# A change to a kernel

A Trainium2 kernel in Tile for eight cores. Each change is traced through the code before it is run; then its result is given, and at the end why.

## The inputs

From the reference program:

~~~python
kernel_name = 'mk_metaformer_d1_conv_nhwc768_r2_ca2980'
~~~

The reference program's inputs, by name, type and shape, before any split over the cores:

~~~text
x: bfloat16 [1, 48, 48, 384]
L0_conv_qkv_w: bfloat16 [384, 1152]
L0_conv_qkv_b: bfloat16 [1152]
L0_conv_proj_w: bfloat16 [384, 384]
L0_conv_proj_b: bfloat16 [384]
L0_conv_rel_pos_h: bfloat16 [95, 32]
L0_conv_rel_pos_w: bfloat16 [95, 32]
L0_ffn_Wg: bfloat16 [384, 8]
L0_ffn_bg: bfloat16 [8]
L0_ffn_W1: bfloat16 [8, 384, 1536]
L0_ffn_b1: bfloat16 [8, 1536]
L0_ffn_W2: bfloat16 [8, 1536, 384]
L0_ffn_b2: bfloat16 [8, 384]
~~~

## The kernel

This version passes the check below.

~~~python
from contextlib import ExitStack
import concourse.bass as bass
from concourse import mybir
from concourse.kernels.custom_comms.mesh import (
    tile_mesh_allgather_device,
    tile_mesh_alltoall_device,
)
BF = mybir.dt.bfloat16
F32 = mybir.dt.float32
F16 = mybir.dt.float16
I32 = mybir.dt.int32
U32 = mybir.dt.uint32
ACTF = mybir.ActivationFunctionType
ALU = mybir.AluOpType
AX = mybir.AxisListType
GROUPS = [list(range(8))]
SCALE = 32 ** -0.5
SHIFT = 40.0
NT = 288
NSLOT = 576
HEADS = [2, 0, 1]
LMIN, LMAX = 1e-25, 1e30
def input_shard_spec():
    return {}
def kernel(tc, ins, outs):
    nc = tc.nc
    x = ins["x"].rearrange("b h w c -> (b h w) c")
    out = outs[0].rearrange("b h w c -> (b h w) c")
    qkv_w, qkv_b = ins["L0_conv_qkv_w"], ins["L0_conv_qkv_b"]
    proj_w, proj_b = ins["L0_conv_proj_w"], ins["L0_conv_proj_b"]
    rph, rpw = ins["L0_conv_rel_pos_h"], ins["L0_conv_rel_pos_w"]
    Wg, bg = ins["L0_ffn_Wg"], ins["L0_ffn_bg"]
    W1, b1, W2, b2 = ins["L0_ffn_W1"], ins["L0_ffn_b1"], ins["L0_ffn_W2"], ins["L0_ffn_b2"]
    pid = nc.sync.partition_id()
    hf = pid % 2
    g = pid // 2
    PE, ACT, DVE, POOL = (mybir.EngineType.PE, mybir.EngineType.Activation, mybir.EngineType.DVE,
                          mybir.EngineType.Pool)
    es = ExitStack()
    with es:
        const = es.enter_context(tc.sbuf_pool(name="const", bufs=1))
        early = es.enter_context(tc.sbuf_pool(name="early", bufs=1))
        wts = es.enter_context(tc.sbuf_pool(name="wts", bufs=1))
        es_c = ExitStack()
        attc = es_c.enter_context(tc.sbuf_pool(name="attc", bufs=1))
        stat = es_c.enter_context(tc.sbuf_pool(name="stat", bufs=3))
        ppool = es_c.enter_context(tc.sbuf_pool(name="ppool", bufs=3))
        es_r = ExitStack()
        pre = es_r.enter_context(tc.sbuf_pool(name="pre", bufs=1, side="right"))
        es_p, es_q = ExitStack(), ExitStack()
        prep = es_p.enter_context(tc.psum_pool(name="prep", bufs=1))
        relw_in = pre.tile([95, 3, 32], BF, name="relw_in")
        relA_in = pre.tile([47, 3, 32], BF, name="relA_in")
        relB_in = pre.tile([47, 3, 32], BF, name="relB_in")
        nc.scalar.dma_start(out=relw_in[:], in_=rpw[:, :].unsqueeze(1).broadcast_to([95, 3, 32]))
        nc.scalar.dma_start(out=relA_in[:], in_=rph[24:71, :].unsqueeze(1).broadcast_to([47, 3, 32]))
        xt = [pre.tile([128, 3, 384], BF, name=f"xt{b}") for b in range(6)]
        wqkv = pre.tile([128, 3, 3, 96], BF, name="wqkv")
        qb = pre.tile([96, 1], BF, name="qb")
        def load_own(c):
            nc.sync.dma_start(
                out=xt[c][:], in_=x[bass.ds(hf * 1152 + c * 384, 384), :].rearrange("(b p) c -> p b c", p=128))
        def load_w(t):
            nc.sync.dma_start(
                out=wqkv[:, :, t, :],
                in_=qkv_w[:, bass.ds(g * 96 + t * 384, 96)].rearrange("(n p) f -> p n f", p=128))
        load_own(0)
        nc.sync.dma_start(out=relB_in[:], in_=rph[bass.ds(hf * 48, 47), :].unsqueeze(1).broadcast_to([47, 3, 32]))
        load_own(1)
        load_w(0)
        nc.sync.dma_start(out=qb[:], in_=qkv_b[bass.ds(g * 96, 96)].unsqueeze(1))
        load_own(2)
        load_w(1)
        load_w(2)
        for c in range(3):
            nc.sync.dma_start(
                out=xt[3 + c][:],
                in_=x[bass.ds(1152 - hf * 1152 + c * 384, 384), :].rearrange("(b p) c -> p b c", p=128))
        wp = early.tile([96, 4, 384], BF, name="wp")
        nc.sync.dma_start(out=wp[:], in_=proj_w.rearrange("(g d) f -> d g f", d=96))
        bv = early.tile([96, 4], BF, name="bv")
        with nc.allow_non_contiguous_dma(reason="tiny"):
            nc.sync.dma_start(out=bv[:], in_=qkv_b[768:1152].rearrange("(g d) -> d g", d=96))
        pb = early.tile([1, 384], BF, name="pb")
        nc.sync.dma_start(out=pb[:], in_=proj_b[:].unsqueeze(0))
        wgt = early.tile([128, 3, 8], BF, name="wgt")
        nc.sync.dma_start(out=wgt[:], in_=Wg.rearrange("(n p) e -> p n e", p=128))
        bgt = early.tile([96, 8], BF, name="bgt")
        nc.sync.dma_start(out=bgt[:], in_=bg[:].partition_broadcast(96))
        b1in = early.tile([96, 128], BF, name="b1in")
        nc.sync.dma_start(out=b1in[:], in_=b1.rearrange("e (n p) -> (e n) p", p=128))
        b2in = early.tile([24, 128], BF, name="b2in")
        nc.sync.dma_start(out=b2in[:], in_=b2.rearrange("e (n p) -> (e n) p", p=128))
        xloc = early.tile([96, 3, 384], BF, name="xloc")
        xv = x.rearrange("(hf t q s j) c -> q hf s j t c", hf=2, t=3, q=3, s=8, j=16)
        for qq in range(3):
            for h2 in range(2):
                p0 = qq * 32 + h2 * 16
                nc.sync.dma_start(out=xloc[p0:p0 + 16, :, :],
                                  in_=xv[qq, h2, bass.ds(pid, 1), :, :, :].rearrange("s j t c -> (s j) t c"))
        w1t, w2t = {}, {}
        def load_expert(e, pool):
            t1 = pool.tile([128, 3, 1536], BF, name=f"w1_{e}")
            nc.sync.dma_start(out=t1[:], in_=W1[e].rearrange("(n p) f -> p n f", p=128))
            t2 = pool.tile([128, 12, 384], BF, name=f"w2_{e}")
            nc.sync.dma_start(out=t2[:], in_=W2[e].rearrange("(n p) f -> p n f", p=128))
            w1t[e] = t1
            w2t[e] = t2
        for e in range(5):
            load_expert(e, wts)
        identf = const.tile([128, 128], F32, name="identf")
        ident = const.tile([128, 128], BF, name="ident")
        identh = const.tile([128, 128], F16, name="identh")
        nhalf = const.tile([128, 9], F32, name="nhalf")
        jrev = pre.tile([95, 95], BF, name="jrev")
        zer = attc.tile([128, 297], BF, name="zer")
        junk = pre.tile([128, 512], BF, name="junk")
        relT = pre.tile([96, 24, 96], BF, name="relT")
        relW = pre.tile([96, 48, 96], BF, name="relW")
        kaug = attc.tile([128, 3, 2304], F16, name="kaug")
        qaug = attc.tile([128, 3, 1152], F16, name="qaug")
        vaug = attc.tile([128, 18, 3, 33], F16, name="vaug")
        attn = attc.tile([128, 9, 96], F16, name="attn")
        okt = attc.tile([128, 3, 9], BF, name="okt")
        xT = pre.tile([128, 3, 2304], F16, name="xT")
        qst = pre.tile([96, 1152], F16, name="qst")
        kst = pre.tile([64, 2304], F16, name="kst")
        ones = early.tile([128, 128], BF, name="ones")
        upper = early.tile([96, 96], BF, name="upper")
        iota576 = early.tile([96, NSLOT], F16, name="iota576")
        iota8 = early.tile([96, 8], F32, name="iota8")
        b1T = early.tile([128, 96], F32, name="b1T")
        b2T = early.tile([128, 24], F32, name="b2T")
        xres = early.tile([96, 3, 384], F32, name="xres")
        wgc = early.tile([128, 3, 8], F32, name="wgc")
        wgh = early.tile([128, 2, 3, 8], BF, name="wgh")
        wpgf = early.tile([96, 4, 8], F32, name="wpgf")
        wpg = early.tile([96, 4, 2, 8], F16, name="wpg")
        xg = early.tile([96, 3, 8], F32, name="xg")
        recv = early.tile([128, 9, 96], F16, name="recv")
        def windows(a, n, w):
            return bass.AP(a.tensor, a.offset, [a.ap[0], [1, n], [1, w]])
        lnst = {}
        def ln_stats(c):
            mv = stat.tile([128, 3, 2], F32, name="mv")
            st = stat.tile([128, 3, 6], F32, name="st")
            for k in range(3):
                nc.vector.bn_stats(out=st[:, k, :], in_=xt[c][:, k, :])
            for k in range(3):
                nc.vector.bn_aggr(out=mv[:, k, :], in_=st[:, k, :])
            rs = stat.tile([128, 3], F32, name="rs")
            nc.gpsimd.tensor_scalar(rs[:], mv[:, :, 1], 1e-6, None, op0=ALU.add)
            nc.gpsimd.tensor_tensor(out=rs[:], in0=rs[:], in1=nhalf[:, 0:3], op=ALU.pow)
            lnst[c] = (mv, rs)
        def ln_norm(c):
            mv, rs = lnst[c]
            xn = pre.tile([128, 3, 384], F16, name="xn", bufs=3)
            for k in range(3):
                nc.vector.tensor_scalar(xn[:, k, :], xt[c][:, k, :], mv[:, k, 0:1], rs[:, k:k + 1],
                                  op0=ALU.subtract, op1=ALU.mult)
            lnst[c] = xn
        def k_mms(ps, c):
            for n in range(3):
                nc.tensor.matmul(ps, wqkv[:, n, 1, :], xT[:, n, c * 384:(c + 1) * 384], start=n == 0, stop=n == 2)
        def v_mms(ps, c):
            for k in range(3):
                kb = 3 * c + k
                for n in range(3):
                    nc.tensor.matmul(ps[:, k, :], xT[:, n, kb * 128:(kb + 1) * 128], wqkv[:, n, 2, :], start=n == 0, stop=n == 2)
        def k_evac(ps, c):
            nc.vector.tensor_scalar(kaug[96:128, 2, c * 384:(c + 1) * 384], ps[64:96, :], SCALE, None, op0=ALU.mult)
            nc.vector.tensor_scalar(kst[:, c * 384:(c + 1) * 384], ps[0:64, :], SCALE, None, op0=ALU.mult)
            for hh in range(2):
                nc.gpsimd.tensor_copy(kaug[96:128, hh, c * 384:(c + 1) * 384], kst[32 * hh:32 * hh + 32, c * 384:(c + 1) * 384])
        def v_evac(ps, c):
            nc.vector.tensor_copy(vaug[:, 3 * c:3 * c + 3, :, 0:32], ps.rearrange("p k (h d) -> p k h d", h=3))
        qv = qaug[:, :, :].rearrange("p h (i w) -> p w h i", w=48)
        qs = qst[:, :].rearrange("p (i w) -> p w i", w=48)
        def relh_mms(pss, col, i0, n):
            for i in range(i0, i0 + n):
                for hh in pss:
                    r = slice(32 * hh, 32 * hh + 32)
                    nc.tensor.matmul(pss[hh][0:96, col + (i - i0) * 48:col + (i - i0 + 1) * 48], relT[r, 23 - i, :],
                                     qst[r, 48 * i:48 * i + 48], start=True, stop=True)
        def relw_mms(pss, col, w0, n):
            for w in range(w0, w0 + n):
                for hh in pss:
                    r = slice(32 * hh, 32 * hh + 32)
                    nc.tensor.matmul(pss[hh][0:96, col + (w - w0) * 24:col + (w - w0 + 1) * 24], relW[r, 47 - w, :],
                                     qs[r, w, :], start=True, stop=True)
        def relw_evac(ps, hh, w0, n):
            nc.vector.tensor_tensor(out=qv[0:96, w0:w0 + n, hh, :], in0=ps[:, 0:24 * n].rearrange("p (w i) -> p w i", i=24),
                                    in1=qv[0:96, w0:w0 + n, hh, :], op=ALU.add)
        with tc.manual_schedule(engines={PE, ACT, DVE, POOL}):
            nc.gpsimd.memset(identf[:], 1.0)
            nc.gpsimd.affine_select(out=identf[:], in_=identf[:], pattern=[[-1, 128]], compare_op=ALU.is_equal,
                                    fill=0.0, base=0, channel_multiplier=1)
            nc.gpsimd.memset(jrev[:], 1.0)
            nc.gpsimd.affine_select(out=jrev[:], in_=jrev[:], pattern=[[1, 95]], compare_op=ALU.is_equal,
                                    fill=0.0, base=-94, channel_multiplier=1)
            nc.gpsimd.memset(nhalf[:], -0.5)
            nc.gpsimd.memset(relT[:, :, 48:96], 0.0)
            nc.gpsimd.memset(relW[:, :, 0:48], 0.0)
            nc.gpsimd.memset(vaug[:, :, :, 32:33], 1.0)
            nc.vector.memset(junk[:], 0.5)
            nc.vector.memset(zer[:], 0.0)
            nc.vector.tensor_copy(ident[:], identf[:])
            nc.vector.tensor_copy(identh[:], identf[:])
            nc.vector.tensor_tensor(
                out=kaug[0:96, 2, :].rearrange("p (a b) -> p a b", a=48),
                in0=ident[0:96, 0:48].unsqueeze(2).broadcast_to([96, 48, 48]),
                in1=ident[0:96, 48:96].unsqueeze(1).broadcast_to([96, 48, 48]), op=ALU.add)
            turn = [0]
            def bank(dt=F32, at=None):
                if at is None:
                    at = turn[0] % 7
                    turn[0] += 1
                return prep.tile([128, 512 if dt == F32 else 1024], dt, name="bk", tag=f"bk{at}")
            warm = prep.tile([128, 512], F32, name="warm", tag="bk7")
            def keep_warm(n):
                for _ in range(n):
                    nc.tensor.matmul(warm[:], junk[:, 0:128], junk[:], start=True, stop=True)
            keep_warm(5)
            pr = bank(BF)
            nc.tensor.transpose(pr[0:96, 0:95], relw_in[:].rearrange("p a b -> p (a b)"), jrev[:])
            nc.tensor.transpose(pr[0:96, 96:143], relA_in[:].rearrange("p a b -> p (a b)"), jrev[0:47, 48:95])
            nc.scalar.copy(relW[:, :, 48:96], windows(pr[0:96, 0:1], 48, 48))
            nc.scalar.copy(relT[:, :, 0:24], windows(pr[0:96, 96:97], 24, 24))
            keep_warm(6)
            pr2 = bank(BF)
            nc.tensor.transpose(pr2[0:96, 0:47], relB_in[:].rearrange("p a b -> p (a b)"), jrev[0:47, 48:95])
            nc.scalar.copy(relT[:, :, 24:48], windows(pr2[0:96, 0:1], 24, 24))
            keep_warm(13)
            def st_tr(c):
                xn = lnst[c]
                for cb in range(3):
                    ps = bank(F16)
                    for k in range(3):
                        nc.tensor.transpose(ps[:, k * 128:(k + 1) * 128], xn[:, k, cb * 128:(cb + 1) * 128], identh[:])
                    (nc.scalar.copy if c < 2 else nc.vector.tensor_copy)(xT[:, cb, c * 384:(c + 1) * 384], ps[:, 0:384])
            def q_mm(c):
                cs = slice(c * 384, (c + 1) * 384)
                ps = bank()
                for n in range(3):
                    nc.tensor.matmul(ps[0:96, 0:384], wqkv[:, n, 0, :], xT[:, n, cs], start=n == 0, stop=n == 2)
                nc.scalar.activation(out=qst[:, cs], in_=ps[0:96, 0:384], func=ACTF.Identity, bias=qb[:, :])
                nc.scalar.activation(out=qaug[96:128, 2, cs], in_=ps[64:96, 0:384], func=ACTF.Identity, bias=qb[64:96, :])
                for hh in range(2):
                    nc.gpsimd.tensor_copy(qaug[96:128, hh, cs], qst[32 * hh:32 * hh + 32, cs])
            def k_mm(c):
                pk = bank()
                k_mms(pk[0:96, 0:384], c)
                k_evac(pk[:, 0:384], c)
            def st_v(c):
                ps = bank()
                v_mms(ps[:, 0:288].rearrange("p (k f) -> p k f", k=3), c)
                nc.scalar.copy(vaug[:, 3 * c:3 * c + 3, :, 0:32], ps[:, 0:288].rearrange("p (k h d) -> p k h d", k=3, h=3))
            ln_stats(0)
            ln_stats(1)
            ln_norm(0)
            ln_stats(2)
            st_tr(0)
            ln_norm(1)
            keep_warm(2)
            q_mm(0)
            ln_norm(2)
            keep_warm(2)
            st_tr(1)
            keep_warm(2)
            q_mm(1)
            k_mm(0)
            keep_warm(2)
            st_tr(2)
            keep_warm(2)
            q_mm(2)
            st_v(0)
            ln_stats(3)
            def rel_h(ps, hh, i0, n):
                nc.scalar.copy(qaug[0:96, hh, 48 * i0:48 * (i0 + n)], ps[0:96, 0:48 * n])
            ra = {2: bank(at=0), 0: bank(at=3), 1: bank(at=4)}
            relh_mms(ra, 0, 0, 10)
            rb = {2: bank(at=1), 0: bank(at=5), 1: bank(at=6)}
            relh_mms(rb, 0, 10, 10)
            c2 = {2: bank(at=2)}
            relh_mms(c2, 0, 20, 4)
            relw_mms(c2, 192, 42, 6)
            for hh in HEADS:
                rel_h(ra[hh], hh, 0, 10)
            for hh in HEADS:
                rel_h(rb[hh], hh, 10, 10)
            rel_h(c2[2], 2, 20, 4)
            wa = {2: bank(at=0), 0: bank(at=3), 1: bank(at=4)}
            relw_mms(wa, 0, 0, 21)
            wb = {2: bank(at=1), 0: bank(at=5), 1: bank(at=6)}
            relw_mms(wb, 0, 21, 21)
            c01 = {0: bank(at=2), 1: bank(at=7)}
            relh_mms(c01, 0, 20, 4)
            relw_mms(c01, 192, 42, 6)
            rel_h(c01[0], 0, 20, 4)
            rel_h(c01[1], 1, 20, 4)
            relw_evac(c2[2][0:96, 192:], 2, 42, 6)
            for hh in HEADS:
                relw_evac(wa[hh][0:96, :], hh, 0, 21)
            for hh in HEADS:
                relw_evac(wb[hh][0:96, :], hh, 21, 21)
            relw_evac(c01[0][0:96, 192:], 0, 42, 6)
            relw_evac(c01[1][0:96, 192:], 1, 42, 6)
            for hh in range(2):
                nc.gpsimd.tensor_copy(kaug[0:96, hh, :], kaug[0:96, 2, :])
            nc.gpsimd.memset(ones[:], 1.0)
            nc.gpsimd.affine_select(out=upper[:], in_=ones[0:96, 0:96], pattern=[[1, 96]], compare_op=ALU.is_gt, fill=0.0,
                                    base=0, channel_multiplier=-1)
            nc.gpsimd.iota(iota576[:], [[1, NSLOT]], base=0, channel_multiplier=0, allow_small_or_imprecise_dtypes=True)
            nc.gpsimd.iota(iota8[:], [[1, 8]], base=0, channel_multiplier=0, allow_small_or_imprecise_dtypes=True)
            es_p.close()
            spool = es_q.enter_context(tc.psum_pool(name="spool", bufs=3, reuse_waits="tile"))
            misc = es_q.enter_context(tc.psum_pool(name="misc", bufs=1, reuse_waits="tile"))
            todo = []
            def t_tr(c, cb):
                xn = lnst[c]
                ps = misc.tile([128, 3, 128], F16, name="mtr", tag="m")
                for k in range(3):
                    nc.tensor.transpose(ps[:, k, :], xn[:, k, cb * 128:(cb + 1) * 128], identh[:])
                nc.vector.tensor_copy(xT[:, cb, c * 384:(c + 1) * 384], ps[:].rearrange("p a b -> p (a b)"))
            def t_k(c):
                ps = misc.tile([128, 384], F32, name="mk", tag="m")
                k_mms(ps[0:96, :], c)
                k_evac(ps[:], c)
            def t_v(c):
                ps = misc.tile([128, 3, 96], F32, name="mvv", tag="m")
                v_mms(ps[:], c)
                v_evac(ps[:], c)
            todo += [lambda: t_v(1), lambda: t_k(2), lambda: (t_v(2), ln_stats(4))]
            for c in range(3, 6):
                for cb in range(3):
                    todo.append(lambda c=c, cb=cb: t_tr(c, cb))
                if c < 5:
                    todo[-1] = lambda c=c: (t_tr(c, 2), ln_norm(c + 1))
                todo.append(lambda c=c: t_k(c))
                todo.append(lambda c=c: t_v(c))
                if c < 4:
                    todo[-1] = lambda c=c: (t_v(c), ln_stats(c + 2))
            def p_b():
                ps = misc.tile([128, 128], BF, name="mb", tag="m")
                nc.tensor.transpose(ps[:, 0:96], b1in[:], ident[0:96, 0:96])
                nc.tensor.transpose(ps[:, 96:120], b2in[:], ident[0:24, 0:24])
                nc.vector.tensor_copy(b1T[:], ps[:, 0:96])
                nc.vector.tensor_copy(b2T[:], ps[:, 96:120])
            wgf = attc.tile([128, 3, 8], F32, name="wgf")
            cmean = attc.tile([128, 128], F32, name="cmean")
            def p_wg():
                nc.gpsimd.memset(cmean[:], 1.0 / 384.0)
                nc.vector.tensor_copy(wgf[:], wgt[:])
            def p_wg2():
                ps = misc.tile([128, 8], F32, name="mg", tag="m")
                for n in range(3):
                    nc.tensor.matmul(ps[:], cmean[:], wgf[:, n, :], start=n == 0, stop=n == 2)
                nc.vector.tensor_tensor(out=wgc[:], in0=wgf[:], in1=ps[:].unsqueeze(1).broadcast_to([128, 3, 8]), op=ALU.subtract)
                nc.vector.tensor_copy(wgh[:, 0, :, :], wgc[:])
                nc.vector.tensor_tensor(out=wgh[:, 1, :, :], in0=wgc[:], in1=wgh[:, 0, :, :], op=ALU.subtract)
            def p_xres():
                ps = misc.tile([96, 384], F32, name="mpb", tag="m")
                for gg in range(4):
                    nc.tensor.matmul(ps[:], bv[:, gg:gg + 1].broadcast_to([96, 96]), wp[:, gg, :], start=gg == 0, stop=False)
                nc.tensor.matmul(ps[:], ones[0:1, 0:96], pb[:], start=False, stop=True)
                for T in range(3):
                    nc.vector.tensor_tensor(out=xres[:, T, :], in0=ps[:], in1=xloc[:, T, :], op=ALU.add)
            wpTs, xrTs = {}, {}
            def p_wpg(gg):
                wpT = attc.tile([128, 3, 96], BF, name="wpT")
                ps = misc.tile([128, 3, 96], BF, name="mwt", tag="m")
                for n in range(3):
                    nc.tensor.transpose(ps[:, n, :], wp[:, gg, n * 128:(n + 1) * 128], ident[0:96, 0:96])
                nc.vector.tensor_copy(wpT[:], ps[:])
                wpTs[gg] = wpT
            def p_wpg2(gg):
                wpT = wpTs[gg]
                ps = misc.tile([96, 2, 8], F32, name="mwg", tag="m")
                for n in range(3):
                    nc.tensor.matmul(ps[:], wpT[:, n, :], wgh[:, :, n, :], start=n == 0, stop=n == 2)
                nc.vector.tensor_copy(wpgf[:, gg, :], ps[:, 0, :])
                nc.vector.tensor_tensor(out=wpgf[:, gg, :], in0=wpgf[:, gg, :], in1=ps[:, 1, :], op=ALU.add)
                nc.vector.tensor_copy(wpg[:, gg, 0, :], wpgf[:, gg, :])
                nc.vector.tensor_tensor(out=wpg[:, gg, 1, :], in0=wpgf[:, gg, :], in1=wpg[:, gg, 0, :], op=ALU.subtract)
            def p_xT(T):
                xrT = attc.tile([128, 3, 96], F32, name="xrT")
                ps = misc.tile([128, 3, 96], F32, name="mxt", tag="m")
                for n in range(3):
                    nc.tensor.transpose(ps[:, n, :], xres[:, T, n * 128:(n + 1) * 128], identf[0:96, 0:96])
                nc.vector.tensor_copy(xrT[:], ps[:])
                xrTs[T] = xrT
            def p_xT2(T):
                xrT = xrTs[T]
                pg = misc.tile([96, 8], F32, name="mxg", tag="m")
                for n in range(3):
                    nc.tensor.matmul(pg[:], xrT[:, n, :], wgc[:, n, :], start=n == 0, stop=n == 2)
                nc.vector.tensor_copy(xg[:, T, :], pg[:])
            posts = [p_b, p_wg, p_wg2, p_xres]
            for gg in range(4):
                posts += [lambda gg=gg: p_wpg(gg), lambda gg=gg: p_wpg2(gg)]
            for T in range(3):
                posts += [lambda T=T: p_xT(T), lambda T=T: p_xT2(T)]
            units = [(hh, kb, q) for hh in HEADS for kb in range(18) for q in range(9)]
            tiles = [units[u0:u0 + 8] for u0 in range(0, len(units), 8)]
            accs, sps = {}, {}
            def s_tile(ti):
                us = tiles[ti]
                sp = spool.tile([128, 1024], F32, name="sp")
                sps[ti] = sp
                i = 0
                while i < len(us):
                    hh, kb, q = us[i]
                    j = i
                    while j < len(us) and us[j][:2] == (hh, kb) and j // 4 == i // 4:
                        j += 1
                    nc.tensor.matmul(sp[:, i * 128:j * 128], kaug[:, hh, kb * 128:(kb + 1) * 128],
                                     qaug[:, hh, q * 128:(q + j - i) * 128], start=True, stop=True)
                    i = j
            s_tile(0)
            t_k(1)
            ln_norm(3)
            s_tile(1)
            for ti, us in enumerate(tiles):
                n = len(us) * 128
                pt = ppool.tile([128, 1024], BF, name="pt")
                nc.scalar.activation(out=pt[:, 0:n], in_=sps.pop(ti)[:, 0:n], func=ACTF.Exp, bias=-SHIFT)
                if ti + 2 < len(tiles):
                    s_tile(ti + 2)
                for _ in range(2 if ti in (0, 1, 4, 7) else 1):
                    if todo:
                        todo.pop(0)()
                        if not todo:
                            es_r.close()
                            late = es.enter_context(tc.sbuf_pool(name="late", bufs=1, side="right"))
                            for e in (5, 6, 7):
                                load_expert(e, late)
                    elif posts and ti >= 20 and ti % 2 == 0:
                        posts.pop(0)()
                for i, (hh, kb, q) in enumerate(us):
                    if kb == 0 and q == 0:
                        accs[hh] = misc.tile([128, 9, 33], F32, name="acc", bufs=1)
                        nc.tensor.matmul(accs[hh][:].rearrange("p a b -> p (a b)"), ident[:], zer[:], start=True, stop=False,
                                         skip_group_check=True)
                    nc.tensor.matmul(accs[hh][:, q, :], pt[:, i * 128:(i + 1) * 128], vaug[:, kb, hh, :], start=False,
                                     stop=kb == 17 and q == 8, skip_group_check=True)
                    if kb == 17 and q == 8:
                        rl = stat.tile([128, 9], F32, name="rl")
                        nc.vector.reciprocal(rl[:], accs[hh][:, :, 32])
                        nc.vector.tensor_tensor(out=attn[:, :, 32 * hh:32 * hh + 32], in0=accs[hh][:, :, 0:32],
                                                in1=rl[:].unsqueeze(2).broadcast_to([128, 9, 32]), op=ALU.mult)
                        nc.vector.tensor_scalar(okt[:, hh, :], accs[hh][:, :, 32], LMIN, None, op0=ALU.is_ge)
                        nc.vector.scalar_tensor_tensor(out=okt[:, hh, :], in0=accs[hh][:, :, 32], scalar=LMAX,
                                                       in1=okt[:, hh, :], op0=ALU.is_le, op1=ALU.mult)
            while posts:
                posts.pop(0)()
            pok = misc.tile([1, 27], F32, name="pok", tag="m")
            nc.tensor.matmul(pok[:], ones[:, 0:1], okt[:].rearrange("p a b -> p (a b)"), start=True, stop=True)
            bad = attc.tile([1, 1], I32, name="bad")
            tot = attc.tile([1, 1], F32, name="tot")
            nc.vector.tensor_reduce(out=tot[:], in_=pok[:], axis=AX.X, op=ALU.add)
            nc.vector.tensor_scalar(bad[:], tot[:], 128.0 * 27.0, None, op0=ALU.not_equal)
        es_q.close()
        flag = nc.values_load(bad[0:1, 0:1], engines=[PE, ACT, DVE, POOL, mybir.EngineType.SP], min_val=0, max_val=1,
                              skip_runtime_bounds_check_because="the flag is 0 or 1")
        with tc.If(flag, preferred_fallthrough_block=False):
            with tc.psum_pool(name="fs", bufs=1) as fs, tc.psum_pool(name="ft", bufs=1) as ft, \
                    tc.sbuf_pool(name="fb", bufs=1) as fb:
                for hh in range(3):
                    for q in range(9):
                        srow = fs.tile([128, 2304], F32, name="srow")
                        for k0 in range(0, 2304, 512):
                            w = min(512, 2304 - k0)
                            nc.tensor.matmul(srow[:, k0:k0 + w], qaug[:, hh, q * 128:(q + 1) * 128], kaug[:, hh, k0:k0 + w],
                                             start=True, stop=True)
                        nm = fb.tile([128, 2], F32, name="nm")
                        nc.vector.reduce_max(out=nm[:, 0:1], in_=srow[:], axis=AX.X)
                        nc.vector.tensor_scalar(nm[:, 0:1], nm[:, 0:1], -1.0, None, op0=ALU.mult)
                        prow = fb.tile([128, 2304], F16, name="prow")
                        nc.scalar.activation(out=prow[:], in_=srow[:], func=ACTF.Exp, bias=nm[:, 0:1])
                        pv = ft.tile([128, 33], F32, name="pv")
                        for kb in range(18):
                            ptp = ft.tile([128, 128], F16, name="ptp")
                            nc.tensor.transpose(ptp[:], prow[:, kb * 128:(kb + 1) * 128], identh[:])
                            pts = fb.tile([128, 128], F16, name="pts", bufs=2)
                            nc.vector.tensor_copy(pts[:], ptp[:])
                            nc.tensor.matmul(pv[:], pts[:], vaug[:, kb, hh, :], start=kb == 0, stop=kb == 17)
                        nc.vector.reciprocal(nm[:, 1:2], pv[:, 32:33])
                        nc.vector.tensor_scalar(attn[:, q, 32 * hh:32 * hh + 32], pv[:, 0:32], nm[:, 1:2], None, op0=ALU.mult)
        tile_mesh_alltoall_device(tc, recv[:].rearrange("p a b -> p (a b)"), attn[:].rearrange("p a b -> p (a b)"),
                                  "R (S j) f -> S (R j) f", replica_groups=GROUPS)
        es_c.close()
        mo = es.enter_context(tc.sbuf_pool(name="mo", bufs=1))
        x2 = mo.tile([96, 3, 384], F32, name="x2")
        xs = mo.tile([128, 3, NSLOT + NT], BF, name="xs")
        nc.gpsimd.memset(xs[:, :, NSLOT:], 0.0)
        y = mo.tile([128, 3, NSLOT + NT], F16, name="y")
        gt = mo.tile([128, 5, 288], F16, name="gt")
        yes = [mo.tile([128, 3, NT], F16, name=f"ye{k}") for k in range(2)]
        for t in yes:
            nc.gpsimd.memset(t[:], 0.0)
        mv2 = mo.tile([96, 3, 2], F32, name="mv2")
        rs2 = mo.tile([96, 3], F32, name="rs2")
        lg = mo.tile([96, 3, 8], F32, name="lg")
        mx = mo.tile([96, 3, 8], F32, name="mx")
        mi = mo.tile([96, 3, 8], U32, name="mi")
        mif = mo.tile([96, 3, 2], F32, name="mif")
        cnt = mo.tile([1, 16], I32, name="cnt")
        pos = mo.tile([96, 3, 2], F32, name="pos")
        gv = mo.tile([96, 3, 2], F32, name="gv")
        ex = mo.tile([96, 3, 8], F32, name="ex")
        sm = mo.tile([96, 3], F32, name="sm")
        es_t = ExitStack()
        rt = es_t.enter_context(tc.sbuf_pool(name="rt", bufs=1))
        aT = rt.tile([96, 4, 288], F16, name="aT")
        xnb = rt.tile([96, 3, 384], BF, name="xnb")
        s1 = rt.tile([96, 3, NSLOT], F16, name="s1")
        s2 = rt.tile([96, 3, NSLOT], BF, name="s2")
        with tc.psum_pool(name="pp", bufs=2) as pp:
            for T in range(3):
                pa = pp.tile([96, 3, 128], F16, name="pa", tag="b", bufs=3)
                for k in range(3):
                    nc.tensor.transpose(pa[:, k, :], recv[:, 3 * T + k, :], identh[:])
                dst = aT[:, :, 96 * T:96 * T + 96].rearrange("p g (q j) -> p q g j", q=3)
                src = pa[:].rearrange("p q (g j) -> p q g j", g=4)
                if T == 1:
                    nc.scalar.copy(dst, src)
                else:
                    nc.vector.tensor_copy(dst, src)
            plg = pp.tile([96, 3, 8], F32, name="plg", tag="c", bufs=1)
            for T in range(3):
                pj = pp.tile([96, 384], F32, name="pj", tag="a")
                for gg in range(4):
                    nc.tensor.matmul(pj[:], aT[:, gg, 96 * T:96 * T + 96], wp[:, gg, :], start=gg == 0, stop=gg == 3)
                for gg in range(4):
                    for k in range(2):
                        nc.tensor.matmul(plg[:, T, :], aT[:, gg, 96 * T:96 * T + 96], wpg[:, gg, k, :], start=gg + k == 0,
                                         stop=gg == 3 and k == 1)
                nc.vector.tensor_tensor(out=x2[:, T, :], in0=pj[:], in1=xres[:, T, :], op=ALU.add)
                st2 = mo.tile([96, 6], F32, name="st2", bufs=2)
                nc.vector.bn_stats(out=st2[:], in_=x2[:, T, :])
                nc.vector.bn_aggr(out=mv2[:, T, :], in_=st2[:])
            nc.gpsimd.tensor_scalar(rs2[:], mv2[:, :, 1], 1e-5, None, op0=ALU.add)
            nc.gpsimd.tensor_tensor(out=rs2[:], in0=rs2[:], in1=nhalf[0:96, 0:3], op=ALU.pow)
            nc.vector.tensor_tensor(out=lg[:], in0=plg[:], in1=xg[:], op=ALU.add)
            nc.vector.tensor_tensor(out=lg[:], in0=lg[:], in1=rs2[:].unsqueeze(2).broadcast_to([96, 3, 8]), op=ALU.mult)
            nc.vector.tensor_tensor(out=lg[:], in0=lg[:], in1=bgt[:].unsqueeze(1).broadcast_to([96, 3, 8]), op=ALU.add)
            for T in range(3):
                nc.vector.max(out=mx[:, T, :], in_=lg[:, T, :])
                nc.vector.max_index(out=mi[:, T, :], in_max=mx[:, T, :], in_values=lg[:, T, :])
            nc.vector.tensor_copy(mif[:], mi[:, :, 0:2])
            oh = rt.tile([96, 3, 2, 8], BF, name="oh")
            gtm = rt.tile([96, 3, 2, 8], BF, name="gtm")
            sel = rt.tile([96, 3, 16], BF, name="sel")
            io = iota8[:].unsqueeze(1).unsqueeze(1).broadcast_to([96, 3, 2, 8])
            ix = mif[:].unsqueeze(3).broadcast_to([96, 3, 2, 8])
            nc.vector.tensor_tensor(out=oh[:], in0=io, in1=ix, op=ALU.is_equal)
            nc.vector.tensor_tensor(out=gtm[:], in0=io, in1=ix, op=ALU.is_gt)
            nc.vector.tensor_tensor(out=sel[:, :, 0:8], in0=oh[:, :, 0, :], in1=oh[:, :, 1, :], op=ALU.add)
            nc.vector.tensor_tensor(out=sel[:, :, 8:16], in0=gtm[:, :, 0, :], in1=gtm[:, :, 1, :], op=ALU.add)
            ppos = pp.tile([96, 3, 8], F32, name="ppos", tag="d", bufs=1)
            for T in range(3):
                ops = [(upper[:], sel[:, T, 0:8])] + [(ones[0:96, 0:96], sel[:, t, 0:8]) for t in range(T)] + \
                      [(ones[0:96, 0:96], sel[:, t, 8:16]) for t in range(3)]
                for i, (l, r) in enumerate(ops):
                    nc.tensor.matmul(ppos[:, T, :], l, r, start=i == 0, stop=i == len(ops) - 1)
            pcnt = pp.tile([128, 16], F32, name="pcnt", tag="c", bufs=1)
            for T in range(3):
                nc.tensor.matmul(pcnt[:], ones[0:96, :], sel[:, T, :], start=T == 0, stop=T == 2)
            pm = rt.tile([96, 3, 2, 8], F32, name="pm")
            nc.vector.tensor_tensor(out=pm[:], in0=ppos[:].unsqueeze(2).broadcast_to([96, 3, 2, 8]), in1=oh[:], op=ALU.mult)
            nc.vector.tensor_reduce(out=pos[:], in_=pm[:], axis=AX.X, op=ALU.add)
            nc.vector.tensor_scalar(cnt[:, 0:8], pcnt[0:1, 0:8], 1.0, None, op0=ALU.max)
            nc.vector.tensor_copy(cnt[:, 8:16], pcnt[0:1, 8:16])
            for T in range(3):
                nc.vector.tensor_scalar(xnb[:, T, :], x2[:, T, :], mv2[:, T, 0:1], rs2[:, T:T + 1], op0=ALU.subtract, op1=ALU.mult)
            for T in range(3):
                nc.vector.tensor_scalar(s1[:, T, :], iota576[:], pos[:, T, 0:1], None, op0=ALU.is_equal)
                nc.vector.scalar_tensor_tensor(out=s2[:, T, :], in0=iota576[:], scalar=pos[:, T, 1:2], in1=s1[:, T, :],
                                               op0=ALU.is_equal, op1=ALU.add)
            nc.vector.tensor_tensor(out=ex[:], in0=mx[:], in1=mx[:, :, 0:1].broadcast_to([96, 3, 8]), op=ALU.subtract)
            nc.scalar.activation(out=ex[:], in_=ex[:], func=ACTF.Exp)
            nc.vector.tensor_reduce(out=sm[:], in_=ex[:], axis=AX.X, op=ALU.add)
            nc.vector.reciprocal(sm[:], sm[:])
            nc.vector.tensor_tensor(out=gv[:], in0=ex[:, :, 0:2], in1=sm[:].unsqueeze(2).broadcast_to([96, 3, 2]), op=ALU.mult)
            for half in range(2):
                for cb in range(3):
                    pgx = pp.tile([128, 288], F32, name="pgx", tag="b", bufs=3)
                    for T in range(3):
                        nc.tensor.matmul(pgx[:], xnb[:, T, cb * 128:(cb + 1) * 128], s2[:, T, half * 288:(half + 1) * 288],
                                         start=T == 0, stop=T == 2)
                    if (half + cb) % 2 == 0:
                        nc.vector.tensor_copy(xs[:, cb, half * 288:(half + 1) * 288], pgx[:])
                    else:
                        nc.scalar.copy(xs[:, cb, half * 288:(half + 1) * 288], pgx[:])
            for T in range(3):
                g2 = rt.tile([96, NSLOT], F16, name="g2", bufs=2)
                nc.vector.tensor_scalar(s1[:, T, :], iota576[:], pos[:, T, 0:1], gv[:, T, 0:1], op0=ALU.is_equal, op1=ALU.mult)
                nc.vector.tensor_scalar(g2[:], iota576[:], pos[:, T, 1:2], gv[:, T, 1:2], op0=ALU.is_equal, op1=ALU.mult)
                nc.vector.tensor_tensor(out=s1[:, T, :], in0=s1[:, T, :], in1=g2[:], op=ALU.add)
                pgt = pp.tile([128, 5, 96], F16, name="pgt", tag="a")
                for sb in range(5):
                    w = min(128, NSLOT - sb * 128)
                    nc.tensor.transpose(pgt[0:w, sb, :], s1[:, T, sb * 128:sb * 128 + w], identh[0:96, 0:96])
                nc.vector.tensor_copy(gt[:, 0:4, T * 96:(T + 1) * 96], pgt[:, 0:4, :])
                nc.vector.tensor_copy(gt[0:64, 4, T * 96:(T + 1) * 96], pgt[0:64, 4, :])
        es_t.close()
        skip = "counts of 288 tokens over 8 experts are in range by construction"
        es_h = ExitStack()
        hpool = es_h.enter_context(tc.sbuf_pool(name="hpool", bufs=2))
        with tc.psum_pool(name="fp", bufs=4) as fp, tc.psum_pool(name="fq", bufs=1) as fq:
            hts, regs, xes = {}, {}, {}
            def prep(p):
                n = nc.values_load(cnt[0:1, p:p + 1], engines=[PE, ACT, DVE], min_val=1, max_val=NT,
                                   skip_runtime_bounds_check_because=skip)
                off = nc.values_load(cnt[0:1, 8 + p:9 + p], engines=[DVE], min_val=0, max_val=NSLOT,
                                     skip_runtime_bounds_check_because=skip)
                if p == 0:
                    xes[p] = xs
                else:
                    xes[p] = hpool.tile([128, 3, NT], BF, name="xe")
                    nc.vector.tensor_copy(xes[p][:], xs[:, :, bass.ds(off, NT)])
                sr = []
                for eng in (nc.tensor, nc.scalar, nc.vector):
                    r = eng.shape_register(p)
                    eng.move_shape([r], [[(1, n)]])
                    sr.append(r)
                regs[p] = (off, sr)
                hts[p] = hpool.tile([128, 12, NT], BF, name="ht")
            def f1(p, fb):
                off, sr = regs[p]
                e = p
                ps = fp.tile([128, NT], F32, name="f1")
                for cb in range(3):
                    nc.tensor.matmul(ps[:].shape_from_register(sr[0]), w1t[e][:, cb, fb * 128:(fb + 1) * 128],
                                     xes[p][:, cb, 0:NT].shape_from_register(sr[0]), start=cb == 0, stop=cb == 2)
                nc.scalar.activation(out=hts[p][:, fb, :].shape_from_register(sr[1]), in_=ps[:].shape_from_register(sr[1]),
                                     func=ACTF.Gelu, bias=b1T[:, e * 12 + fb:e * 12 + fb + 1])
            def f2(p, fb, yps):
                off, sr = regs[p]
                e = p
                for cb in range(3):
                    nc.tensor.matmul(yps[cb][:].shape_from_register(sr[0]), w2t[e][:, fb, cb * 128:(cb + 1) * 128],
                                     hts[p][:, fb, :].shape_from_register(sr[0]), start=fb == 0, stop=fb == 11)
            def f2_out(p, yps):
                off, sr = regs[p]
                e = p
                for cb in range(3):
                    nc.vector.tensor_scalar(yes[p % 2][:, cb, :].shape_from_register(sr[2]), yps[cb][:].shape_from_register(sr[2]),
                                            b2T[:, e * 3 + cb:e * 3 + cb + 1], None, op0=ALU.add)
                nc.vector.tensor_copy(y[:, :, bass.ds(off, NT)], yes[p % 2][:])
            with tc.manual_schedule(engines={PE, ACT, DVE}):
                prep(0)
                prep(1)
                for fb in range(12):
                    f1(0, fb)
                for p in range(8):
                    yps = [fq.tile([128, NT], F32, name=f"f2_{cb}") for cb in range(3)]
                    for fb in range(12):
                        if p < 7:
                            f1(p + 1, fb)
                        f2(p, fb, yps)
                    if p < 6:
                        prep(p + 2)
                    f2_out(p, yps)
        es_h.close()
        fin = es.enter_context(tc.sbuf_pool(name="fin", bufs=1))
        ys = fin.tile([128, 5, 384], F16, name="ys")
        mine = fin.tile([96, 3, 384], BF, name="mine")
        ov = out.rearrange("(h t q s j) c -> t q h j s c", h=2, t=3, q=3, s=8, j=16)
        with tc.psum_pool(name="cp", bufs=2) as cp:
            for sb in range(5):
                w = min(128, NSLOT - sb * 128)
                pys = cp.tile([128, 3, 128], F16, name="pys")
                for cb in range(3):
                    nc.tensor.transpose(pys[0:w, cb, :], y[:, cb, sb * 128:sb * 128 + w], identh[:])
                if sb % 2:
                    nc.vector.tensor_copy(ys[0:w, sb, :], pys[0:w, :, :].rearrange("p a b -> p (a b)"))
                else:
                    nc.scalar.copy(ys[0:w, sb, :], pys[0:w, :, :].rearrange("p a b -> p (a b)"))
            for T in range(3):
                po = cp.tile([96, 384], F32, name="po")
                for sb in range(5):
                    w = min(128, NSLOT - sb * 128)
                    nc.tensor.matmul(po[:], gt[0:w, sb, T * 96:(T + 1) * 96], ys[0:w, sb, :], start=sb == 0, stop=sb == 4)
                nc.vector.tensor_tensor(out=mine[:, T, :], in0=po[:], in1=x2[:, T, :], op=ALU.add)
                ev = fin.tile([96, 8, 384], BF, name="ev", bufs=2)
                tile_mesh_allgather_device(tc, ev[:], mine[:, T, :], "R p f -> S p R f", replica_groups=GROUPS, stream=T)
                for q3 in range(3):
                    for h2 in range(2):
                        p0 = q3 * 32 + h2 * 16
                        nc.sync.dma_start(out=ov[T, q3, h2], in_=ev[p0:p0 + 16, :, :])
~~~

## The check

Each version is built for the chip and then run in the instruction-level simulator with its race detector on. The run must end, and the outputs must be finite and agree with the reference within bounds. A version can fail by a data race, a semaphore race, a deadlock, NaN or inf, wrong values, a read of memory that it has not written, or a refusal by the build. The simulator fills memory that was never written with NaN and refuses most reads of bytes that still belong to an earlier tile. Tile gives a tile its slot at its first write; tiles of one tag take their slots in the order in which the code first writes them, while other ready work may be reordered; a deadlock over slots is found when the kernel is built.

## Change 1, to the kernel above

~~~diff
--- before.py
+++ after.py
@@ -216,7 +216,9 @@
                     at = turn[0] % 7
                     turn[0] += 1
                 return prep.tile([128, 512 if dt == F32 else 1024], dt, name="bk", tag=f"bk{at}")
-            warm = prep.tile([128, 512], F32, name="warm", tag="bk7")
+            for k in range(7):
+                bank(at=k)
+            warm = bank(at=7)
             def keep_warm(n):
                 for _ in range(n):
                     nc.tensor.matmul(warm[:], junk[:, 0:128], junk[:], start=True, stop=True)
@@ -277,6 +279,7 @@
             ln_stats(3)
             def rel_h(ps, hh, i0, n):
                 nc.scalar.copy(qaug[0:96, hh, 48 * i0:48 * (i0 + n)], ps[0:96, 0:48 * n])
+            keep_warm(4)
             ra = {2: bank(at=0), 0: bank(at=3), 1: bank(at=4)}
             relh_mms(ra, 0, 0, 10)
             rb = {2: bank(at=1), 0: bank(at=5), 1: bank(at=6)}
@@ -289,22 +292,28 @@
             for hh in HEADS:
                 rel_h(rb[hh], hh, 10, 10)
             rel_h(c2[2], 2, 20, 4)
+            keep_warm(4)
             wa = {2: bank(at=0), 0: bank(at=3), 1: bank(at=4)}
             relw_mms(wa, 0, 0, 21)
+            keep_warm(3)
             wb = {2: bank(at=1), 0: bank(at=5), 1: bank(at=6)}
             relw_mms(wb, 0, 21, 21)
-            c01 = {0: bank(at=2), 1: bank(at=7)}
+            keep_warm(3)
+            relw_evac(c2[2][0:96, 192:], 2, 42, 6)
+            relw_evac(wa[2][0:96, :], 2, 0, 21)
+            relw_evac(wa[0][0:96, :], 0, 0, 21)
+            c01 = {0: bank(at=2), 1: bank(at=3)}
             relh_mms(c01, 0, 20, 4)
             relw_mms(c01, 192, 42, 6)
             rel_h(c01[0], 0, 20, 4)
             rel_h(c01[1], 1, 20, 4)
-            relw_evac(c2[2][0:96, 192:], 2, 42, 6)
-            for hh in HEADS:
-                relw_evac(wa[hh][0:96, :], hh, 0, 21)
-            for hh in HEADS:
-                relw_evac(wb[hh][0:96, :], hh, 21, 21)
+            keep_warm(3)
+            relw_evac(wb[2][0:96, :], 2, 21, 21)
+            relw_evac(wa[1][0:96, :], 1, 0, 21)
             relw_evac(c01[0][0:96, 192:], 0, 42, 6)
             relw_evac(c01[1][0:96, 192:], 1, 42, 6)
+            relw_evac(wb[0][0:96, :], 0, 21, 21)
+            relw_evac(wb[1][0:96, :], 1, 21, 21)
             for hh in range(2):
                 nc.gpsimd.tensor_copy(kaug[0:96, hh, :], kaug[0:96, 2, :])
             nc.gpsimd.memset(ones[:], 1.0)
~~~

### Trace

1. The hunks, in order.
 - Hunk 1: seven calls `bank(at=k)`, k = 0..6, whose results are dropped; `warm` becomes `bank(at=7)` instead of an explicit `prep.tile` of tag `bk7`.
 - Hunk 2: `keep_warm(4)` on PE before `ra` is created, writing tag `bk7`.
 - Hunk 3: four more `keep_warm` calls (4, 3, 3, 3). `c01[1]` moves from tag `bk7` to tag `bk3`. The DVE evacuations of `c2[2]`, `wa[2]` and `wa[0]` move ahead of `c01`. The remaining evacuations run in the order `wb[2]`, `wa[1]`, `c01[0]`, `c01[1]`, `wb[0]`, `wb[1]`. They touch PSUM tags 0 to 6 and `qaug` rows 0 to 95.

2. Hunk 1. Does a dropped tile hold a bank? A tile takes its slot at its first write, and these seven are never written or read, so none occupies `bk0` to `bk6`. With `at` given, `turn[0]` is not advanced, so the first real `bank(BF)` still takes `bk0`. Each tag is one bank: 512 F32 or 1024 two-byte elements is 2048 bytes. Eight tags are eight banks of 2 KiB, all of PSUM as the Trainium skill's PSUM page gives it. `warm` is again [128, 512] F32 under `bk7`. Nothing fails here by the printed lines.

3. The added `keep_warm` calls. Each matmul writes all of `warm` with `start=True, stop=True`, from `junk`, which `nc.vector.memset(junk[:], 0.5)` wrote. No reader of `warm` exists. In the old code `c01[1]` was to follow `warm` in `bk7`, and a later write to `warm` would have conflicted with that. Now `c01[1]` is at `bk3`, so `bk7` stays with `warm` until `es_p.close()`. `junk` lives in `pre`, closed only after the last `todo` item. This closes.

4. Slots of the moved tiles. Could PE wait for ever?
 - `wa` takes `bk0`, `bk3`, `bk4` after `rel_h(ra[hh], ...)` on ACT, and those copies depend on PE work already issued.
 - `wb` takes `bk1`, `bk5`, `bk6` after `rel_h(rb[hh], ...)`, likewise earlier.
 - `c01[0]` takes `bk2` after both readers of `c2[2]`: the ACT copy `rel_h(c2[2], 2, 20, 4)` and the DVE `relw_evac(c2[2][0:96, 192:], 2, 42, 6)`. Both now precede it in code.
 - `c01[1]` takes `bk3` after `relw_evac(wa[0][0:96, :], 0, 0, 21)`, also earlier.
 Through PSUM the moved DVE evacuations need PE results of `c2` and `wa` only, and no result of `c01`. No cycle follows.

5. PSUM columns of `c01`. `relh_mms(c01, 0, 20, 4)` writes columns 0 to 191 (4 × 48). `relw_mms(c01, 192, 42, 6)` writes columns 192 to 335 (6 × 24). Both fit 512, and the evacuation slice `192:` with `0:24 * n` = 144 columns matches. Each head's tile is in its own bank. This closes.

6. Now the second operand of the moved evacuations. `relw_evac` is an in-place add: `in1=qv[0:96, w0:w0 + n, hh, :]`, output to the same place. `qv` is `qaug[...].rearrange("p h (i w) -> p w h i", w=48)`, so the final `:` runs over all i = 0..23, with flat column 48·i + w. Who has written those columns, per head, before each add?

7. Head 2, first moved calls. `rel_h(ra[2], 2, 0, 10)` writes columns 0 to 479, `rel_h(rb[2], 2, 10, 10)` writes 480 to 959, and `rel_h(c2[2], 2, 20, 4)` writes 960 to 1151. All three stand before `relw_evac(c2[2]...)`, `relw_evac(wa[2]...)` and `relw_evac(wb[2]...)`. So all 24 rows of i are present for head 2. The moves for this head are sound.

8. Head 0, call `relw_evac(wa[0][0:96, :], 0, 0, 21)`. It reads columns 48·i + w for w = 0..20 and i = 0..23.
 - First trip, i = 0: columns 0 to 20, written by `rel_h(ra[0], 0, 0, 10)`.
 - Middle, i = 12: columns 576 to 596, written by `rel_h(rb[0], 0, 10, 10)`.
 - Last, i = 23: columns 1104 to 1124. For head 0 the writer of columns 960 to 1151 is `rel_h(c01[0], 0, 20, 4)`, which now stands after this call.
 Could another line have filled rows 0 to 95 of head 0 there? `q_mm` writes `qaug[96:128, ...]` only, and no memset of `qaug` exists. For i = 20..23 the add therefore reads 4 × 21 = 84 columns on 96 partitions that nothing has written.

9. Can the scheduler put `rel_h(c01[0], ...)` first? The block is `tc.manual_schedule(engines={PE, ACT, DVE, POOL})`, and dependencies follow the traced access order: the add comes first and the copy is a later writer of the same bytes, ordered after it. Moreover `c01[1]`, written together with `c01[0]` by `relh_mms`, needs `bk3`, which this very add must release. The order is fixed.

10. What follows from that read? `attc` is an early pool and `qaug` is its only user at those bytes so far, so the bytes are never-written NaN fill. The add writes NaN back into the 84 columns. Then `rel_h(c01[0], 0, 20, 4)` overwrites columns 960 to 1151 with the height term alone. The NaN does not persist into the scores, but the width term for head 0, i = 20..23, w = 0..20 is lost. So even if the read went unremarked, 84 of 1152 queries would lack a bias term in one head.

11. Remaining evacuations. `relw_evac(wa[1][0:96, :], 1, 0, 21)` comes after `rel_h(c01[1], 1, 20, 4)`, so head 1 is complete. `relw_evac(c01[0]...)` (w 42..47) and `relw_evac(wb[0]...)` (w 21..41) come after `rel_h(c01[0], ...)`; both are sound. The GpSimd copies of `kaug` are untouched. Only the `wa[0]` move is broken.

12. Weighing. The unwritten read of `qaug` by the `wa[0]` add is certain on every schedule and comes first in the run. NaN appearing at that add is its symptom, and finite but wrong scores are the later effect of the overwrite. No deadlock or race was found. The forecast is a failure by reading never-written memory, with NaN on the way as the nearest alternative label.

Verdict before the run: it reads memory that it has not written, or goes out of bounds (chance of passing: 3 in 100).

### Result

The version read memory that it had not written, or went out of bounds.

~~~text
concourse.bass_interp.WorkerFailure: Worker process crashed during simulation: 1 (exit code 1), 2 (exit code 1), 3 (exit code 1), 4 (exit code 1), 5 (exit code 1), 6 (exit code 1), 7 (exit code 1), 8 (exit code 1)
Worker 1 raised RuntimeError: Attempt to read data for sbuf tensor qaug_195 (id: 45) accessed memory that's partially uninitialized
(The other workers' errors are in this exception's `raised`, and on stderr.)
~~~

## Why change 1 failed

Another version passed the same check. Against the failing version:

~~~diff
--- before.py
+++ after.py
@@ -300,17 +300,16 @@
             relw_mms(wb, 0, 21, 21)
             keep_warm(3)
             relw_evac(c2[2][0:96, 192:], 2, 42, 6)
-            relw_evac(wa[2][0:96, :], 2, 0, 21)
-            relw_evac(wa[0][0:96, :], 0, 0, 21)
-            c01 = {0: bank(at=2), 1: bank(at=3)}
+            c01 = {0: bank(at=2), 1: bank(at=7)}
             relh_mms(c01, 0, 20, 4)
             relw_mms(c01, 192, 42, 6)
             rel_h(c01[0], 0, 20, 4)
             rel_h(c01[1], 1, 20, 4)
-            keep_warm(3)
+            relw_evac(wa[2][0:96, :], 2, 0, 21)
             relw_evac(wb[2][0:96, :], 2, 21, 21)
+            relw_evac(c01[0][0:96, 192:], 0, 42, 6)
+            relw_evac(wa[0][0:96, :], 0, 0, 21)
             relw_evac(wa[1][0:96, :], 1, 0, 21)
-            relw_evac(c01[0][0:96, 192:], 0, 42, 6)
             relw_evac(c01[1][0:96, 192:], 1, 42, 6)
             relw_evac(wb[0][0:96, :], 0, 21, 21)
             relw_evac(wb[1][0:96, :], 1, 21, 21)
~~~

The failing version calls `relw_evac(wa[0][0:96, :], 0, 0, 21)` before `rel_h(c01[0], 0, 20, 4)`. `relw_evac` adds in place: `in1=qv[0:96, w0:w0 + n, hh, :]` spans every i from 0 to 23. For head 0, rows i = 20..23 (columns 960 to 1151 of `qaug[0:96, 0, :]`) have one writer besides the in-place adds, that `rel_h`. At the add, 4 × 21 = 84 columns on 96 partitions are unwritten, while i = 0..19 are filled by `rel_h` of `ra[0]` and `rb[0]`. That matches "partially uninitialized" for `qaug`; the message does not name the instruction, but every other printed read of `qaug` stands after the writers of all the columns that it covers, which leaves this add.

The deciding rule, no read of unwritten memory, comes from the stated check and the message; the missing writer comes from the code.

In the repair, placing `relw_evac(wa[0][0:96, :], 0, 0, 21)` after `rel_h(c01[0], 0, 20, 4)` cures the fault. `bank(at=7)` for `c01[1]` makes that possible: at `bk3` it needed the bank that this add releases. The original kernel was protected by the same order.

A chip would be harmed (not run): the code lets the later `rel_h` overwrite columns 960 to 1151, so the width term for those 84 queries of head 0 is lost, whatever the bytes held.

The trace in hindsight. Step 8 decided it: the columns 1104 to 1124 at i = 23, their sole writer besides the in-place adds and the count of 84 all recount correctly.

Step 3 holds, its clause "a later write to `warm` would have conflicted with that" included: it concerns a write after `c01[1]` has followed `warm` in `bk7`, such as the failing version's `keep_warm(3)` after `rel_h(c01[1], 1, 20, 4)`, which the repair drops. The passing repair puts `c01[1]` back at `bk7` and still runs `keep_warm(4)` and `keep_warm(3)` before it. No `keep_warm` call is printed after `c01` in either the old code or the repair.

The result settles that the read is refused, so step 10's course of a NaN add followed by an overwrite was not reached in the simulator. Step 9 rests partly on how the manual schedule orders accesses.

To carry over. When an in-place add is moved earlier, list the writers of every column its strided operand covers, per head, and check that each precedes it; here a 21-wide slice in w crossed all 24 rows of i.
